# A change to a kernel

A Trainium2 kernel in raw Bass for eight cores. Each change is traced through the code before it is run; then its result is given, and at the end why.

## The kernel

This version passes the check below. Parts that the changes do not touch are left out, as marked.

~~~python
import numpy as np
from contextlib import ExitStack
import concourse.bass as bass
import concourse.mybir as mybir
from concourse.bass_utils import run_bass_kernel_spmd
F32 = mybir.dt.float32
BF16 = mybir.dt.bfloat16
AF = mybir.ActivationFunctionType
ALU = mybir.AluOpType
D = 1024
NCH = 8
H = 16
W = 128
WPS = 32
STW = 4
EPS = 1e-5
NEG = -1.0e30
NP = 3
NT = 4
NM = 8
NR = 5
def build_program(n_windows=64):
    assert n_windows % STW == 0
    NW = n_windows
    NST = NW // STW
    TOK = NW * W
    nc = bass.Bass("TRN2", target_bir_lowering=False)
    x_h = nc.dram_tensor("x", [TOK, D], F32, kind="ExternalInput").ap()
    xt_h = nc.dram_tensor("xt", [NST, 128, NCH, STW * W], F32, kind="ExternalInput").ap()
    wq_h = nc.dram_tensor("Wq", [D, D], F32, kind="ExternalInput").ap()
    wk_h = nc.dram_tensor("Wk", [D, D], F32, kind="ExternalInput").ap()
    wv_h = nc.dram_tensor("Wv", [D, D], F32, kind="ExternalInput").ap()
    wo_h = nc.dram_tensor("Wo", [D, D], F32, kind="ExternalInput").ap()
    wft_h = nc.dram_tensor("WfT", [D, D], F32, kind="ExternalInput").ap()
    bq_h = nc.dram_tensor("bq", [128, NCH], F32, kind="ExternalInput").ap()
    bk_h = nc.dram_tensor("bk", [128, NCH], F32, kind="ExternalInput").ap()
    bv_h = nc.dram_tensor("bv", [128, NCH], F32, kind="ExternalInput").ap()
    bo_h = nc.dram_tensor("bo", [D], F32, kind="ExternalInput").ap()
    bf_h = nc.dram_tensor("bf", [D], F32, kind="ExternalInput").ap()
    vrt_h = nc.dram_tensor("VrT", [32, D], F32, kind="ExternalInput").ap()
    ct_h = nc.dram_tensor("CT", [32, D], F32, kind="ExternalInput").ap()
    out_h = nc.dram_tensor("out", [TOK, D], F32, kind="ExternalOutput").ap()
    ctx = ExitStack()
    def S(*a):
        return ctx.enter_context(nc.sbuf_tensor(*a))
    def P(*a):
        return ctx.enter_context(nc.psum_tensor(*a))
    def sem(name):
        return ctx.enter_context(nc.semaphore(name))
# ... lines 50 to 53 left out
    wt = S("wt", [128, NCH, D], BF16)
# ... lines 55 to 61 left out
    xT = S("xT", [128, 2, NCH, STW * W], BF16)
    qT = S("qT", [128, 2, NCH, STW * W], BF16)
    kT = S("kT", [128, NCH, 2 * STW * W], BF16)
    v_sb = S("v_sb", [128, 2 * STW, D], BF16)
    ms = S("ms", [128, NM, 2 * W], F32)
    pr = S("pr", [128, NP, D], BF16)
    pT = S("pT", [128, NT, NCH, W], BF16)
    ao = S("ao", [128, D], BF16)
    aoT = S("aoT", [128, NCH, W], BF16)
    bo_bc = S("bo_bc", [128, D], F32)
    x2b = S("x2b", [128, D], BF16)
    x2T = S("x2T", [128, NCH, W], BF16)
    res = S("res", [128, NR, D], F32)
    mneg = S("mneg", [128, 2, H], F32)
    sums = S("sums", [128, 2, H], F32)
    rec = S("rec", [128, 2, H], F32)
    bst = S("bst", [128, 2, 2, 2, 6], F32)
    mv = S("mv", [128, 2, 2, 2], F32)
    negm = S("negm", [128, 2, 2, 1], F32)
    lnv = S("lnv", [128, 2, 2, 1], F32)
    rstd = S("rstd", [128, 2, 2, 1], F32)
    nmr = S("nmr", [128, 2, 2, 1], F32)
    raw = [w[:].rearrange("p c f -> p (c f)").bitcast(F32)[:, i * D:(i + 1) * D]
           for w in (wt, wo) for i in range(4)]
    ct = xT[0:32, 0, 4:6, :].rearrange("p c f -> p (c f)")
    vrt = xT[0:32, 0, 6:8, :].rearrange("p c f -> p (c f)")
    bvx = x2T
    wf_st = [v_sb[:, i:i + 2, :].rearrange("p a f -> p (a f)").bitcast(F32) for i in (4, 6)]
    wf_st += [res[:, 3, :], res[:, 4, :]]
    dn = [P(f"dn{i}", [128, 512], F32) for i in range(4)]
    sh = [P(f"sh{i}", [128, 512], F32) for i in range(4)]
    all8 = dn + sh
    s_const = sem("s_const")
    s_zero = sem("s_zero")
    s_bias = sem("s_bias")
    s_raw = [sem(f"s_raw{i}") for i in range(8)]
    s_ca = sem("s_ca")
    s_cd = sem("s_cd")
    s_cp = sem("s_cp")
    s_p = sem("s_p")
    s_pa = sem("s_pa")
    s_pd = sem("s_pd")
    s_cv = sem("s_cv")
    s_bf = sem("s_bf")
    s_bo = sem("s_bo")
# ... lines 107 to 109 left out
    s_dense = sem("s_dense")
# ... lines 111 to 122 left out
    s_x2b = sem("s_x2b")
    s_x2t = sem("s_x2t")
    s_x2 = sem("s_x2")
    s_y1p = sem("s_y1p")
    s_y2p = sem("s_y2p")
    s_out = sem("s_out")
    s_res = [sem(f"s_res{i}") for i in range(NR)]
    s_st = [sem(f"s_st{i}") for i in range(NR)]
    def first(w):
        return w % WPS == 0
    chunks = []
# ... lines 134 to 137 left out
    place = {c: i for i, c in enumerate(chunks)}
    def home(i):
        return i % 8 if i < 28 else i % 4
    def landed(i):
        return 16 * (i // 8 + 1 if i < 28 else 4 + (i - 28) // 4 + 1)
    def cast_from(i):
        kind, c = chunks[i]
        if kind in "xy":
            return xt_h["xy".index(kind), :, 2 * c:2 * c + 2, :].rearrange("p c f -> p (c f)")
        return {"q": wq_h, "k": wk_h, "v": wv_h, "o": wo_h}[kind][c * 128:(c + 1) * 128, :]
    def cast_to(i):
        kind, c = chunks[i]
        if kind in "xy":
            return xT[:, "xy".index(kind), 2 * c:2 * c + 2, :].rearrange("p c f -> p (c f)")
        return {"q": wq, "k": wk, "v": wv, "o": wo}[kind][:, c, :]
    def wait_cast(e, i):
        if i >= 28:
            e.wait_ge(s_cp, i - 27)
        else:
            e.wait_ge(s_cd if i % 2 == 0 else s_ca, i // 2 + 1)
    def quad_banks(j):
        return sh[0:2] if j in (0, 3) else sh[2:4]
    number, evicted_by, nth = {}, {}, {}
    by_number = []
    def count(g, engine):
        number[g] = len(by_number)
        by_number.append(g)
        evicted_by[g] = engine
        nth[g] = 1 + sum(1 for o in by_number[:-1] if evicted_by[o] is engine)
    def qkv_group(st, i):
        if i < 16:
            return ("QK"[i % 2], st, i // 2)
        return ("V", st, (i - 16) // 2, (i - 16) % 2)
    def qkv_groups(s, a, b):
        st = s // STW + 1
        if st >= NST:
            return []
        return [qkv_group(st, 6 * (s % STW) + i) for i in range(a, b)]
    def fold_chunks(s, place):
        return {(1, 3): [0], (1, 4): [1], (1, 5): [2], (1, 6): [3],
                (2, 1): [4], (2, 2): [5], (2, 3): [6], (2, 4): [7]}.get((s, place), [])
    def wo_first(s):
        return s >= NW - STW
    def count_qkv(g):
        count(g, "DVE" if g[0] == "K" or (g[0] == "V" and g[3] == 1) else "ACT")
    def count_fold(s, place):
        for c in fold_chunks(s, place):
            count(("E", c, 0), "DVE")
            count(("E", c, 1), "DVE")
    for s in range(NW + 2):
        for g in qkv_groups(s, 0, 2):
# ... lines 189 to 193 left out
        for g in qkv_groups(s, 3, 4):
            count_qkv(g)
        count_fold(s, 3)
        for g in qkv_groups(s, 4, 6):
            count_qkv(g)
        count_fold(s, 4)
        if s >= 2 and not wo_first(s):
            count(("WF", s - 2, 0), "DVE")
            count(("WF", s - 2, 1), "DVE")
        count_fold(s, 5)
        if s == 1:
            count(("B", 0), "DVE")
            count(("B", 1), "DVE")
        if 1 <= s <= NW:
            count(("WO", s - 1, 0), "DVE")
            count(("WO", s - 1, 1), "DVE")
        if s >= 2 and wo_first(s):
            count(("WF", s - 2, 0), "DVE")
            count(("WF", s - 2, 1), "DVE")
        count_fold(s, 6)
    with ctx:
        block = ctx.enter_context(nc.Block())
        @block.sync
        def _(e):
            def load_chunk(i):
                if i >= 5:
                    e.wait_ge(s_raw[home(i - 5)], landed(i - 5))
                if i >= 28:
                    wait_cast(e, i - 4)
                elif i >= 8:
                    wait_cast(e, i - 8)
                e.dma_start(out=raw[home(i)], in_=cast_from(i)).then_inc(s_raw[home(i)], 16)
            for i in range(36):
                load_chunk(i)
                if i == 9:
                    for src, dst in [(bq_h, bqc), (bk_h, bkc), (bv_h, bvc)]:
                        e.dma_start(out=dst[:], in_=src[:, :]).then_inc(s_bias, 16)
            e.dma_start(out=res[:, 0, :], in_=x_h[0:W, :]).then_inc(s_res[0], 16)
            e.dma_start(out=bo_bc[:], in_=bo_h.rearrange("(o f) -> o f", o=1).broadcast_to([128, D])
                        ).then_inc(s_bo, 16)
            def load_wf(c):
                if c >= 4:
                    e.wait_ge(s_dd, nth["E", c - 4, 1])
                e.dma_start(out=wf_st[c % 4], in_=wft_h[c * 128:(c + 1) * 128, :]).then_inc(s_wf[c % 4], 16)
            def transpose_p(n):
                e.wait_ge(s_e, 4 * (n + 1))
                if n >= NT:
                    e.wait_ge(s_av, (n - NT) // 2 + 1)
                e.dma_start_transpose(pT[:, n % NT], pr[:, n % NP, :]).then_inc(s_pt[n % NT], 16)
            def transpose_x2(w):
                e.wait_ge(s_x2b, w + 1)
                if w >= 1:
                    e.wait_ge(s_dense, number["WF", w - 1, 1] + 1)
                e.dma_start_transpose(x2T[:], x2b[:]).then_inc(s_x2t, 16)
            for s in range(NW + 3):
                if s >= 3:
                    w = s - 3
                    e.wait_ge(s_out, w + 1)
                    e.dma_start(out=out_h[w * W:(w + 1) * W, :], in_=res[:, w % NR, :]
                                ).then_inc(s_st[w % NR], 16)
                if 2 <= s <= NW + 1 and not wo_first(s - 1):
                    transpose_x2(s - 2)
                if s == 2:
                    load_wf(6)
                    load_wf(7)
                if s < NW:
                    transpose_p(4 * s)
                if s == 0:
                    load_chunk(36)
                    load_chunk(37)
                if 1 <= s <= NW:
                    w = s - 1
                    e.wait_ge(s_ao, 2 * w + 2)
                    if w >= 1:
                        e.wait_ge(s_dense, number["WO", w - 1, 1] + 1)
                    e.dma_start_transpose(aoT[:], ao[:]).then_inc(s_aot, 16)
                if s < NW:
                    transpose_p(4 * s + 1)
                if s == 0:
                    load_chunk(38)
                    load_chunk(39)
                if s + 1 < NW:
                    w = s + 1
                    if w >= NR:
                        e.wait_ge(s_st[w % NR], 16 * (w // NR))
                    elif w >= 3:
                        e.wait_ge(s_dd, nth["E", w + 3, 1])
                    e.dma_start(out=res[:, w % NR, :], in_=x_h[w * W:(w + 1) * W, :]
                                ).then_inc(s_res[w % NR], 16)
                if s < NW:
                    transpose_p(4 * s + 2)
                if s == 1:
                    load_wf(4)
                if s < NW:
                    transpose_p(4 * s + 3)
                if s == 0:
                    for c in range(4):
                        load_wf(c)
                if s == 1:
                    load_wf(5)
                if 1 <= s <= NW and wo_first(s):
                    transpose_x2(s - 1)
            for i in range(NR):
                e.wait_ge(s_st[i], 16 * ((NW - 1 - i) // NR + 1))
        @block.tensor
        def _(e):
            def free_bank(g):
                n = number[g]
                if n >= 4:
                    o = by_number[n - 4]
                    e.wait_ge(s_da if evicted_by[o] == "ACT" else s_dd, nth[o])
                return dn[n % 4]
            def project_q(st, co):
                bank = free_bank(("Q", st, co))
                for ci in range(NCH):
                    t = e.matmul(bank[:], wq[:, ci, co * 128:(co + 1) * 128], xT[:, st % 2, ci, :],
                                 start=(ci == 0), stop=(ci == NCH - 1))
                t.then_inc(s_dense, 1)
            def project_k(st, co):
                bank = free_bank(("K", st, co))
                for ci in range(NCH):
                    t = e.matmul(bank[:], wk[:, ci, co * 128:(co + 1) * 128], xT[:, st % 2, ci, :],
                                 start=(ci == 0), stop=(ci == NCH - 1))
                t.then_inc(s_dense, 1)
            def project_v(st, tc, half):
                bank = free_bank(("V", st, tc, half))
                for ci in range(NCH):
                    t = e.matmul(bank[:], xT[:, st % 2, ci, tc * W:(tc + 1) * W],
                                 wv[:, ci, half * 512:(half + 1) * 512],
                                 start=(ci == 0), stop=(ci == NCH - 1))
                t.then_inc(s_dense, 1)
            def project(s, a, b):
                for g in qkv_groups(s, a, b):
                    if s % STW == 0 and a == 0 and g[0] == "Q":
                        if g[1] == 1:
                            wait_cast(e, place["y", 3])
                        else:
                            e.wait_ge(s_xt[g[1] % 2], 64 * ((g[1] - 2) // 2 + 1))
                    if g[0] == "Q":
                        project_q(g[1], g[2])
                    elif g[0] == "K":
                        project_k(g[1], g[2])
                    else:
                        project_v(g[1], g[2], g[3])
            def fold(s, place):
                for c in fold_chunks(s, place):
                    if c == 0:
                        e.wait_ge(s_cv, 32)
                    for half in range(2):
                        bank = free_bank(("E", c, half))
                        e.matmul(bank[:], vrt[:, c * 128:(c + 1) * 128],
                                 ct[:, half * 512:(half + 1) * 512], start=True, stop=True
                                 ).then_inc(s_dense, 1)
            def scores(w, j):
                sc = quad_banks(j)
                if w % STW == 0 and w > 0 and j == 0:
                    e.wait_ge(s_da, nth["Q", w // STW, NCH - 1])
                    e.wait_ge(s_dd, nth["K", w // STW, NCH - 1])
                if w == 0 and j == 0:
                    e.wait_ge(s_pa, 12)
                    e.wait_ge(s_pd, 12)
                if j == 0 and w > 0:
                    e.wait_ge(s_t, H * w)
                elif j == 2:
                    e.wait_ge(s_t, H * w + 8)
                elif j == 3 and w > 0:
                    e.wait_ge(s_ao, 2 * w)
                elif j == 3:
                    e.wait_ge(s_t, 4)
                for hp in range(2):
                    co = 2 * j + hp
                    at = 256 * hp
                    cur = (w % 8) * W
                    for r in range(2):
                        rows = slice(64 * r, 64 * r + 64)
                        q_sl = qT[rows, (w // STW) % 2, co, (w % STW) * W:(w % STW + 1) * W]
                        if first(w):
                            e.matmul(sc[r][:, at + W:at + 2 * W], q_sl, kT[rows, co, cur:cur + W],
                                     start=True, stop=True).then_inc(s_s, 1)
                        elif w % 8 == 0:
                            e.matmul(sc[r][:, at:at + W], q_sl, kT[rows, co, 7 * W:8 * W],
                                     start=True, stop=True)
                            e.matmul(sc[r][:, at + W:at + 2 * W], q_sl, kT[rows, co, cur:cur + W],
                                     start=True, stop=True).then_inc(s_s, 1)
                        else:
                            e.matmul(sc[r][:, at:at + 2 * W], q_sl, kT[rows, co, cur - W:cur + W],
                                     start=True, stop=True).then_inc(s_s, 1)
            def attend(w):
                e.wait_ge(s_t, H * (w + 1) + 4 if w + 1 < NW else H * NW)
                if w % STW == 0 and w > 0:
                    e.wait_ge(s_da, nth["V", w // STW, 3, 0])
                    e.wait_ge(s_dd, nth["V", w // STW, 3, 1])
                for b in range(2):
                    for j in range(2 * b, 2 * b + 2):
# ... lines 388 to 400 left out
            def ffn(w):
                if w == 0:
                    e.wait_ge(s_dd, nth["E", 7, 1])
                e.wait_ge(s_x2t, 16 * (w + 1))
                for half in range(2):
                    bank = free_bank(("WF", w, half))
                    for ci in range(NCH):
                        t = e.matmul(bank[:], x2T[:, ci, :], wt[:, ci, half * 512:(half + 1) * 512],
                                     start=(ci == 0), stop=(ci == NCH - 1))
                    t.then_inc(s_dense, 1)
            def out_proj(w):
                e.wait_ge(s_aot, 16 * (w + 1))
                for half in range(2):
                    bank = free_bank(("WO", w, half))
                    for ci in range(NCH):
                        t = e.matmul(bank[:], aoT[:, ci, :], wo[:, ci, half * 512:(half + 1) * 512],
                                     start=(ci == 0), stop=(ci == NCH - 1))
                    t.then_inc(s_dense, 1)
            for m in range(3):
                for ci in range(NCH):
                    if m == 0 and ci % 2 == 0:
                        wait_cast(e, place["x", ci // 2])
                    wait_cast(e, place["qkv"[m], ci])
                    for b in range(8):
                        if m > 0 and ci == 0:
                            e.wait_ge(s_pa if b % 2 == 0 else s_pd, 4 * (m - 1) + b // 2 + 1)
                        if m < 2:
                            t = e.matmul(all8[b][:], (wq, wk)[m][:, ci, b * 128:(b + 1) * 128],
# ... lines 429 to 434 left out
                        if ci == NCH - 1:
                            t.then_inc(s_p, 1)
            for s in range(NW + 2):
                if s < NW:
# ... lines 439 to 447 left out
                fold(s, 3)
                if s < NW:
                    scores(s, 2)
                    scores(s, 3)
                project(s, 4, 6)
                fold(s, 4)
                if s >= 2 and not wo_first(s):
                    ffn(s - 2)
                fold(s, 5)
                if s == 1:
                    e.wait_ge(s_bvx, 1)
                    wait_cast(e, place["o", 7])
                    for half in range(2):
                        bank = free_bank(("B", half))
                        for ci in range(NCH):
                            t = e.matmul(bank[:], bvx[:, ci, :], wo[:, ci, half * 512:(half + 1) * 512],
                                         start=(ci == 0), stop=(ci == NCH - 1))
                        t.then_inc(s_dense, 1)
                if 1 <= s <= NW:
                    out_proj(s - 1)
                if s >= 2 and wo_first(s):
                    ffn(s - 2)
                fold(s, 6)
        @block.scalar
        def _(e):
            def evict_q(st, co):
                g = ("Q", st, co)
                e.wait_ge(s_dense, number[g] + 1)
                e.activation(qT[:, st % 2, co, :], dn[number[g] % 4][:], AF.Identity,
                             bias=bqc[:, co:co + 1], scale=1.0).then_inc(s_da, 1)
            def evict_v(st, tc):
                g = ("V", st, tc, 0)
                e.wait_ge(s_dense, number[g] + 1)
                e.copy(v_sb[:, (st * STW + tc) % 8, 0:512], dn[number[g] % 4][:]).then_inc(s_da, 1)
            def evict_first(m):
                for b in range(0, 8, 2):
                    e.wait_ge(s_p, 8 * m + b + 1)
                    if m == 0:
                        if b == 0:
                            e.wait_ge(s_bias, 48)
                        e.activation(qT[:, 0, b, :], all8[b][:], AF.Identity, bias=bqc[:, b:b + 1],
                                     scale=1.0).then_inc(s_pa, 1)
                    elif m == 1:
                        e.activation(kT[:, b, 0:STW * W], all8[b][:], AF.Identity,
                                     bias=bkc[:, b:b + 1], scale=1.0).then_inc(s_pa, 1)
                    else:
                        e.copy(v_sb[:, b // 2, 0:512], all8[b][:]).then_inc(s_pa, 1)
            def evict(s, a, b):
                for g in qkv_groups(s, a, b):
                    if g[0] == "Q":
                        evict_q(g[1], g[2])
                    elif g[0] == "V" and g[3] == 0:
                        evict_v(g[1], g[2])
            def exps(w, j):
                n = 4 * w + j
                lo = W if first(w) else 0
                if n >= NP:
                    m = n - NP
                    e.wait_ge(s_pt[m % NT], 16 * (m // NT + 1))
                if j == 0 and w >= 2:
                    e.wait_ge(s_rec, w - 1)
                for hh in range(4):
                    h = 4 * j + hh
                    i = H * w + h
                    e.wait_ge(s_t, i + 1)
                    e.activation(pr[:, n % NP, 256 * hh + lo:256 * hh + 256], ms[:, i % NM, lo:2 * W],
                                 AF.Exp, bias=mneg[:, w % 2, h:h + 1], scale=-1.0,
                                 accum_out=sums[:, w % 2, h:h + 1]).then_inc(s_e, 1)
            def norm_factors(k, w, s_read, read):
                p = w % 2
                if w >= 2:
                    e.wait_ge(s_read, read)
                e.wait_ge(s_bn[k], 4 * w + 3)
                e.activation(lnv[:, k, p, :], mv[:, k, p, 1:2], AF.Ln, bias=eps_c[:], scale=1.0
                             ).then_inc(s_rs[k], 1)
                e.wait_ge(s_rs[k], 3 * w + 1)
                e.activation(rstd[:, k, p, :], lnv[:, k, p, :], AF.Exp, scale=-0.5).then_inc(s_rs[k], 1)
                e.wait_ge(s_rs[k], 3 * w + 2)
                e.wait_ge(s_bn[k], 4 * w + 4)
                e.activation(nmr[:, k, p, :], negm[:, k, p, :], AF.Identity, scale=rstd[:, k, p, :]
                             ).then_inc(s_rs[k], 1)
            def first_norm(w):
                norm_factors(0, w, s_x2, w - 1)
                if w >= 1:
                    e.wait_ge(s_x2t, 16 * w)
                e.wait_ge(s_rs[0], 3 * w + 3)
                e.activation(x2b[:], res[:, w % NR, :], AF.Identity, bias=nmr[:, 0, w % 2, :],
                             scale=rstd[:, 0, w % 2, :]).then_inc(s_x2b, 1)
            for i in range(1, 28, 2):
                e.wait_ge(s_raw[home(i)], landed(i))
                e.copy(cast_to(i), raw[home(i)]).then_inc(s_ca, 1)
                if chunks[i] == ("k", 1):
                    evict_first(0)
                if chunks[i] == ("v", 1):
                    evict_first(1)
            evict_first(2)
            e.wait_ge(s_const, 2)
            e.wait_ge(s_zero, 1)
            for s in range(NW + 2):
                if 2 <= s <= NW + 1 and not wo_first(s - 1):
                    first_norm(s - 2)
                if s < NW:
                    exps(s, 0)
                evict(s, 0, 2)
                if s < NW:
                    exps(s, 1)
                evict(s, 2, 4)
                if s < NW:
                    exps(s, 2)
                evict(s, 4, 6)
                if s < NW:
                    exps(s, 3)
                if 1 <= s <= NW and wo_first(s):
                    first_norm(s - 1)
                if s >= 2:
                    norm_factors(1, s - 2, s_out, s - 3)
        @block.vector
        def _(e):
            def evict_k(st, co):
                g = ("K", st, co)
                at = (st % 2) * STW * W
                e.wait_ge(s_dense, number[g] + 1)
                e.tensor_scalar(out=kT[:, co, at:at + STW * W], in0=dn[number[g] % 4][:],
                                scalar1=bkc[:, co:co + 1], scalar2=None, op0=ALU.add
                                ).then_inc(s_dd, 1)
            def evict_v(st, tc):
                g = ("V", st, tc, 1)
                e.wait_ge(s_dense, number[g] + 1)
                e.tensor_copy(out=v_sb[:, (st * STW + tc) % 8, 512:1024], in_=dn[number[g] % 4][:]
                              ).then_inc(s_dd, 1)
            def evict(s, a, b):
                for g in qkv_groups(s, a, b):
                    if g[0] == "K":
                        evict_k(g[1], g[2])
                    elif g[0] == "V" and g[3] == 1:
                        evict_v(g[1], g[2])
            def evict_first(m):
                for b in range(1, 8, 2):
                    e.wait_ge(s_p, 8 * m + b + 1)
                    if m == 0:
                        if b == 1:
                            e.wait_ge(s_bias, 48)
                        e.tensor_scalar(out=qT[:, 0, b, :], in0=all8[b][:], scalar1=bqc[:, b:b + 1],
                                        scalar2=None, op0=ALU.add).then_inc(s_pd, 1)
                    elif m == 1:
                        e.tensor_scalar(out=kT[:, b, 0:STW * W], in0=all8[b][:],
                                        scalar1=bkc[:, b:b + 1], scalar2=None, op0=ALU.add
                                        ).then_inc(s_pd, 1)
                    else:
                        e.tensor_copy(out=v_sb[:, b // 2, 512:1024], in_=all8[b][:]).then_inc(s_pd, 1)
            def fold(s, place):
                for c in fold_chunks(s, place):
                    if c == 0:
                        e.wait_ge(s_cp, 12)
                    e.wait_ge(s_wf[c % 4], 16 * (c // 4 + 1))
                    for half in range(2):
                        g = ("E", c, half)
                        hs = slice(half * 512, (half + 1) * 512)
                        e.wait_ge(s_dense, number[g] + 1)
                        e.tensor_tensor(out=wt[:, c, hs], in0=dn[number[g] % 4][:],
                                        in1=wf_st[c % 4][:, hs], op=ALU.add).then_inc(s_dd, 1)
            def mask_max(w, j):
                n = 4 * w + j
                lo = W if first(w) else 0
                e.wait_ge(s_s, 4 * n + 4)
                for hh in range(4):
                    h = 4 * j + hh
                    i = H * w + h
                    if i >= NM:
                        e.wait_ge(s_e, i - NM + 1)
                    at = 256 * (hh // 2)
                    e.tensor_tensor_reduce(
                        out=ms[:, i % NM, lo:2 * W], in0=quad_banks(j)[hh % 2][:, at + lo:at + 2 * W],
                        in1=mask[:, lo:2 * W], scale=-0.125, scalar=3.0e38, op0=ALU.add, op1=ALU.min,
                        accum_out=mneg[:, w % 2, h:h + 1]).then_inc(s_t, 1)
            def normalise(w):
# ... lines 624 to 628 left out
                for b in range(2):
                    e.wait_ge(s_av, 2 * w + b + 1)
                    e.tensor_tensor(
# ... lines 632 to 634 left out
                        op=ALU.mult).then_inc(s_ao, 1)
            def add_and_stats(k, w, kind, s_pre):
                p = w % 2
                y = res[:, w % NR, :]
                e.wait_ge(s_pre, w + 1)
                for half in range(2):
                    g = (kind, w, half)
                    hs = slice(half * 512, (half + 1) * 512)
                    e.wait_ge(s_dense, number[g] + 1)
                    e.scalar_tensor_tensor(out=y[:, hs], in0=dn[number[g] % 4][:], scalar=1.0,
                                           in1=y[:, hs], op0=ALU.mult, op1=ALU.add).then_inc(s_dd, 1)
                for half in range(2):
                    e.wait_ge(s_dd, nth[kind, w, half])
                    e.bn_stats(bst[:, k, p, half, :], y[:, half * 512:(half + 1) * 512]
                               ).then_inc(s_bn[k], 1)
                e.wait_ge(s_bn[k], 4 * w + 2)
                if w >= 2:
                    e.wait_ge(s_rs[k], 3 * (w - 2) + 3)
                e.bn_aggr(mv[:, k, p, :], bst[:, k, p, :, :]).then_inc(s_bn[k], 1)
                e.wait_ge(s_bn[k], 4 * w + 3)
                e.tensor_scalar(out=negm[:, k, p, :], in0=mv[:, k, p, 0:1], scalar1=-1.0, scalar2=None,
                                op0=ALU.mult).then_inc(s_bn[k], 1)
            for i in range(0, 28, 2):
                e.wait_ge(s_raw[home(i)], landed(i))
                e.tensor_copy(out=cast_to(i), in_=raw[home(i)]).then_inc(s_cd, 1)
                if chunks[i] == ("q", 6):
                    e.memset(pr[:], 0.0).then_inc(s_zero, 1)
                    e.wait_ge(s_bias, 48)
                    e.tensor_copy(out=bvx[:], in_=bvc[:].unsqueeze(2).broadcast_to([128, NCH, W])
                                  ).then_inc(s_bvx, 1)
                if chunks[i] == ("k", 0):
                    evict_first(0)
                if chunks[i] == ("v", 0):
                    evict_first(1)
            evict_first(2)
            e.wait_ge(s_const, 3)
            for s in range(NW + 2):
                if s < NW:
                    mask_max(s, 0)
                    mask_max(s, 1)
                evict(s, 0, 2)
# ... lines 676 to 680 left out
                fold(s, 3)
                if s < NW:
                    mask_max(s, 2)
                    mask_max(s, 3)
                evict(s, 4, 6)
                fold(s, 4)
                if s >= 2 and not wo_first(s):
                    add_and_stats(1, s - 2, "WF", s_y2p)
                fold(s, 5)
                if s == 1:
                    e.wait_ge(s_bo, 16)
                    for half in range(2):
                        g = ("B", half)
                        hs = slice(half * 512, (half + 1) * 512)
                        e.wait_ge(s_dense, number[g] + 1)
                        e.tensor_tensor(out=bcomb_bc[:, hs], in0=dn[number[g] % 4][:],
                                        in1=bo_bc[:, hs], op=ALU.add).then_inc(s_dd, 1)
                if 1 <= s <= NW:
                    add_and_stats(0, s - 1, "WO", s_y1p)
                if s >= 2 and wo_first(s):
                    add_and_stats(1, s - 2, "WF", s_y2p)
                fold(s, 6)
        @block.gpsimd
        def _(e):
            e.memset(mask[:], 0.0).then_inc(s_const, 1)
            e.memset(eps_c[:], EPS).then_inc(s_const, 1)
            e.wait_ge(s_const, 2)
            e.affine_select(out=mask[:, W:2 * W], in_=mask[:, W:2 * W], compare_op=ALU.is_ge, fill=NEG,
                            base=0, pattern=[[-1, 128]], channel_multiplier=1).then_inc(s_const, 1)
            for i in range(28, 40):
                if chunks[i] == ("o", 0):
                    wait_cast(e, place["v", 2])
                    wait_cast(e, place["v", 3])
                e.wait_ge(s_raw[home(i)], landed(i))
                e.tensor_copy(out=cast_to(i), in_=raw[home(i)]).then_inc(s_cp, 1)
            e.wait_ge(s_p, 24)
            e.dma_start(out=ct, in_=ct_h[:, :]).then_inc(s_cv, 16)
            e.dma_start(out=vrt, in_=vrt_h[:, :]).then_inc(s_cv, 16)
            e.dma_start(out=bffn_bc[:], in_=bf_h.rearrange("(o f) -> o f", o=1).broadcast_to([128, D])
                        ).then_inc(s_bf, 16)
            def load_x(st, i):
                e.dma_start(out=xT[:, st % 2, 2 * i:2 * i + 2, :], in_=xt_h[st, :, 2 * i:2 * i + 2, :]
                            ).then_inc(s_xt[st % 2], 16)
            def second_input(w):
                y = res[:, w % NR, :]
                e.wait_ge(s_x2b, w + 1)
                e.tensor_scalar(out=y, in0=y, scalar1=rstd[:, 0, w % 2, :], scalar2=nmr[:, 0, w % 2, :],
                                op0=ALU.mult, op1=ALU.add).then_inc(s_x2, 1)
                e.wait_ge(s_x2, w + 1)
                e.tensor_tensor(out=y, in0=y, in1=bffn_bc[:], op=ALU.add).then_inc(s_y2p, 1)
            for s in range(NW + 2):
                st = s // STW + 2
                if st < NST:
                    if s % STW == 0 and s > 0:
                        e.wait_ge(s_dense, number["V", st - 2, 3, 1] + 1)
                    if s == 3:
                        e.wait_ge(s_dense, number["E", 7, 1] + 1)
                        load_x(st, 2)
                    if s != 2:
                        load_x(st, s % STW)
                if s == 2:
                    e.wait_ge(s_bf, 16)
                if 2 <= s <= NW + 1 and not wo_first(s - 1):
                    second_input(s - 2)
                if s < NW:
                    y = res[:, s % NR, :]
                    if s == 1:
                        e.wait_ge(s_dd, nth["B", 1])
                        e.wait_ge(s_res[0], 16)
                        e.tensor_tensor(out=res[:, 0, :], in0=res[:, 0, :], in1=bcomb_bc[:], op=ALU.add
                                        ).then_inc(s_y1p, 1)
                    if s >= 1:
                        e.wait_ge(s_res[s % NR], 16 * (s // NR + 1))
                        e.tensor_tensor(out=y, in0=y, in1=bcomb_bc[:], op=ALU.add).then_inc(s_y1p, 1)
                if 1 <= s <= NW and wo_first(s):
                    second_input(s - 1)
                if 2 <= s <= NW + 1:
                    w = s - 2
                    y = res[:, w % NR, :]
                    e.wait_ge(s_rs[1], 3 * w + 3)
                    e.tensor_scalar(out=y, in0=y, scalar1=rstd[:, 1, w % 2, :], scalar2=nmr[:, 1, w % 2, :],
                                    op0=ALU.mult, op1=ALU.add).then_inc(s_out, 1)
    mybir.codegen_inst_isa_subclasses(nc)
    return nc
def kernel(L0_attn_x, L0_attn_Wq, L0_attn_bq, L0_attn_Wk, L0_attn_bk,
           L0_attn_Wv, L0_attn_bv, L0_attn_Wo, L0_attn_bo,
           L0_ffn_W, L0_ffn_b, L0_ffn_V_r, L0_ffn_C):
    x = np.ascontiguousarray(np.asarray(L0_attn_x, dtype=np.float32))
    B, SL, DM = x.shape
# ... lines 770 to 773 left out
    def columns(b):
        return np.ascontiguousarray(np.asarray(b, np.float32).reshape(NCH, 128).T)
# ... lines 776 to 796 left out
    res = run_bass_kernel_spmd(nc, in_maps, core_ids=list(range(n_cores)))
# ... lines 798 to 801 left out
~~~

## The check

Each version is built for the chip and then run in the instruction-level simulator with its race detector on. The run must end, and the outputs must be finite and agree with the reference within bounds. A version can fail by a data race, a semaphore race, a deadlock, NaN or inf, wrong values, a read of memory that it has not written, or a refusal by the build. The simulator fills memory that was never written with NaN and refuses most reads of bytes that still belong to an earlier tile. The race detector takes semaphore waits and drains, with what follows from them, as order. Queue order serves between TensorE's matmuls and transposes, except in the row-tile case below; on another engine it does not order a compute instruction's write after an earlier compute instruction's read, whatever the distance. It also counts as data races, when nothing orders them, two engines on one PSUM bank and 32-partition quadrant, reads included; two matmuls from different row tiles of one tiling mode into one bank and quadrant; and two Pool instructions in which different Q7 cores both read or both write the same 16 partitions, the cores being counted from each operand's start partition. A wait on an engine's compute instruction covers its earlier compute instructions. Most reads of SBUF or PSUM bytes last written under another tensor's name are refused, padding included.

## Change 1, to the kernel above

~~~diff
--- before.py
+++ after.py
@@ -69,6 +69,8 @@
     ao = S("ao", [128, D], BF16)
     aoT = S("aoT", [128, NCH, W], BF16)
     bo_bc = S("bo_bc", [128, D], F32)
+    vrt = S("vrt", [32, D], BF16)
+    ct = S("ct", [32, D], BF16)
     x2b = S("x2b", [128, D], BF16)
     x2T = S("x2T", [128, NCH, W], BF16)
     res = S("res", [128, NR, D], F32)
@@ -83,9 +85,8 @@
     nmr = S("nmr", [128, 2, 2, 1], F32)
     raw = [w[:].rearrange("p c f -> p (c f)").bitcast(F32)[:, i * D:(i + 1) * D]
            for w in (wt, wo) for i in range(4)]
-    ct = xT[0:32, 0, 4:6, :].rearrange("p c f -> p (c f)")
-    vrt = xT[0:32, 0, 6:8, :].rearrange("p c f -> p (c f)")
     bvx = x2T
+    x2T_tail = xT[:, 0, 0:2, :].rearrange("p c f -> p (c f)").rearrange("p (c f) -> p c f", f=W)
     wf_st = [v_sb[:, i:i + 2, :].rearrange("p a f -> p (a f)").bitcast(F32) for i in (4, 6)]
     wf_st += [res[:, 3, :], res[:, 4, :]]
     dn = [P(f"dn{i}", [128, 512], F32) for i in range(4)]
@@ -151,10 +152,12 @@
             return xT[:, "xy".index(kind), 2 * c:2 * c + 2, :].rearrange("p c f -> p (c f)")
         return {"q": wq, "k": wk, "v": wv, "o": wo}[kind][:, c, :]
     def wait_cast(e, i):
-        if i >= 28:
-            e.wait_ge(s_cp, i - 27)
+        if i >= 32:
+            e.wait_ge(s_cp, i - 31)
         else:
             e.wait_ge(s_cd if i % 2 == 0 else s_ca, i // 2 + 1)
+    def x2T_of(w):
+        return x2T_tail if w >= TAIL - 2 and w % 2 == 1 else x2T
     def quad_banks(j):
         return sh[0:2] if j in (0, 3) else sh[2:4]
     number, evicted_by, nth = {}, {}, {}
@@ -174,10 +177,15 @@
             return []
         return [qkv_group(st, 6 * (s % STW) + i) for i in range(a, b)]
     def fold_chunks(s, place):
-        return {(1, 3): [0], (1, 4): [1], (1, 5): [2], (1, 6): [3],
-                (2, 1): [4], (2, 2): [5], (2, 3): [6], (2, 4): [7]}.get((s, place), [])
-    def wo_first(s):
-        return s >= NW - STW
+        return {(1, 5): [0], (1, 6): [1], (2, 1): [2, 3], (2, 2): [4], (2, 3): [5, 6],
+                (2, 4): [7]}.get((s, place), [])
+    TAIL = NW - STW
+    def ffn_of(s):
+        if s < TAIL:
+            return [s - 2] if s >= 2 else []
+        if s == TAIL:
+            return []
+        return [s - 3] if s <= NW else [s - 3, s - 2]
     def count_qkv(g):
         count(g, "DVE" if g[0] == "K" or (g[0] == "V" and g[3] == 1) else "ACT")
     def count_fold(s, place):
@@ -197,9 +205,9 @@
         for g in qkv_groups(s, 4, 6):
             count_qkv(g)
         count_fold(s, 4)
-        if s >= 2 and not wo_first(s):
-            count(("WF", s - 2, 0), "DVE")
-            count(("WF", s - 2, 1), "DVE")
+        for w in ffn_of(s):
+            count(("WF", w, 0), "DVE")
+            count(("WF", w, 1), "DVE")
         count_fold(s, 5)
         if s == 1:
             count(("B", 0), "DVE")
@@ -207,30 +215,24 @@
         if 1 <= s <= NW:
             count(("WO", s - 1, 0), "DVE")
             count(("WO", s - 1, 1), "DVE")
-        if s >= 2 and wo_first(s):
-            count(("WF", s - 2, 0), "DVE")
-            count(("WF", s - 2, 1), "DVE")
         count_fold(s, 6)
     with ctx:
         block = ctx.enter_context(nc.Block())
         @block.sync
         def _(e):
             def load_chunk(i):
-                if i >= 5:
-                    e.wait_ge(s_raw[home(i - 5)], landed(i - 5))
+                if i >= 3:
+                    e.wait_ge(s_raw[home(i - 3)], landed(i - 3))
                 if i >= 28:
                     wait_cast(e, i - 4)
                 elif i >= 8:
                     wait_cast(e, i - 8)
                 e.dma_start(out=raw[home(i)], in_=cast_from(i)).then_inc(s_raw[home(i)], 16)
-            for i in range(36):
+            for i in range(34):
                 load_chunk(i)
                 if i == 9:
                     for src, dst in [(bq_h, bqc), (bk_h, bkc), (bv_h, bvc)]:
                         e.dma_start(out=dst[:], in_=src[:, :]).then_inc(s_bias, 16)
-            e.dma_start(out=res[:, 0, :], in_=x_h[0:W, :]).then_inc(s_res[0], 16)
-            e.dma_start(out=bo_bc[:], in_=bo_h.rearrange("(o f) -> o f", o=1).broadcast_to([128, D])
-                        ).then_inc(s_bo, 16)
             def load_wf(c):
                 if c >= 4:
                     e.wait_ge(s_dd, nth["E", c - 4, 1])
@@ -242,25 +244,29 @@
                 e.dma_start_transpose(pT[:, n % NT], pr[:, n % NP, :]).then_inc(s_pt[n % NT], 16)
             def transpose_x2(w):
                 e.wait_ge(s_x2b, w + 1)
-                if w >= 1:
+                if w >= TAIL - 1:
+                    e.wait_ge(s_dense, number["WF", w - 2, 1] + 1)
+                elif w >= 1:
                     e.wait_ge(s_dense, number["WF", w - 1, 1] + 1)
-                e.dma_start_transpose(x2T[:], x2b[:]).then_inc(s_x2t, 16)
+                e.dma_start_transpose(x2T_of(w)[:, :, :], x2b[:]).then_inc(s_x2t, 16)
             for s in range(NW + 3):
-                if s >= 3:
-                    w = s - 3
+                for w in ffn_of(s - 1):
                     e.wait_ge(s_out, w + 1)
                     e.dma_start(out=out_h[w * W:(w + 1) * W, :], in_=res[:, w % NR, :]
                                 ).then_inc(s_st[w % NR], 16)
-                if 2 <= s <= NW + 1 and not wo_first(s - 1):
+                if 2 <= s <= NW + 1:
                     transpose_x2(s - 2)
+                if s == 2:
+                    load_wf(5)
+                if s < NW:
+                    transpose_p(4 * s)
                 if s == 2:
                     load_wf(6)
                     load_wf(7)
-                if s < NW:
-                    transpose_p(4 * s)
                 if s == 0:
+                    load_chunk(34)
+                    load_chunk(35)
                     load_chunk(36)
-                    load_chunk(37)
                 if 1 <= s <= NW:
                     w = s - 1
                     e.wait_ge(s_ao, 2 * w + 2)
@@ -270,8 +276,12 @@
                 if s < NW:
                     transpose_p(4 * s + 1)
                 if s == 0:
+                    load_chunk(37)
                     load_chunk(38)
                     load_chunk(39)
+                    e.dma_start(out=res[:, 0, :], in_=x_h[0:W, :]).then_inc(s_res[0], 16)
+                    e.dma_start(out=bo_bc[:], in_=bo_h.rearrange("(o f) -> o f", o=1).broadcast_to(
+                        [128, D])).then_inc(s_bo, 16)
                 if s + 1 < NW:
                     w = s + 1
                     if w >= NR:
@@ -282,17 +292,15 @@
                                 ).then_inc(s_res[w % NR], 16)
                 if s < NW:
                     transpose_p(4 * s + 2)
-                if s == 1:
-                    load_wf(4)
                 if s < NW:
                     transpose_p(4 * s + 3)
                 if s == 0:
-                    for c in range(4):
-                        load_wf(c)
+                    load_wf(0)
+                    load_wf(1)
                 if s == 1:
-                    load_wf(5)
-                if 1 <= s <= NW and wo_first(s):
-                    transpose_x2(s - 1)
+                    load_wf(2)
+                    load_wf(3)
+                    load_wf(4)
             for i in range(NR):
                 e.wait_ge(s_st[i], 16 * ((NW - 1 - i) // NR + 1))
         @block.tensor
@@ -326,6 +334,7 @@
                 for g in qkv_groups(s, a, b):
                     if s % STW == 0 and a == 0 and g[0] == "Q":
                         if g[1] == 1:
+                            wait_cast(e, place["y", 2])
                             wait_cast(e, place["y", 3])
                         else:
                             e.wait_ge(s_xt[g[1] % 2], 64 * ((g[1] - 2) // 2 + 1))
@@ -405,7 +414,7 @@
                 for half in range(2):
                     bank = free_bank(("WF", w, half))
                     for ci in range(NCH):
-                        t = e.matmul(bank[:], x2T[:, ci, :], wt[:, ci, half * 512:(half + 1) * 512],
+                        t = e.matmul(bank[:], x2T_of(w)[:, ci, :], wt[:, ci, half * 512:(half + 1) * 512],
                                      start=(ci == 0), stop=(ci == NCH - 1))
                     t.then_inc(s_dense, 1)
             def out_proj(w):
@@ -451,8 +460,8 @@
                     scores(s, 3)
                 project(s, 4, 6)
                 fold(s, 4)
-                if s >= 2 and not wo_first(s):
-                    ffn(s - 2)
+                for w in ffn_of(s):
+                    ffn(w)
                 fold(s, 5)
                 if s == 1:
                     e.wait_ge(s_bvx, 1)
@@ -465,8 +474,6 @@
                         t.then_inc(s_dense, 1)
                 if 1 <= s <= NW:
                     out_proj(s - 1)
-                if s >= 2 and wo_first(s):
-                    ffn(s - 2)
                 fold(s, 6)
         @block.scalar
         def _(e):
@@ -533,18 +540,19 @@
                 e.wait_ge(s_rs[0], 3 * w + 3)
                 e.activation(x2b[:], res[:, w % NR, :], AF.Identity, bias=nmr[:, 0, w % 2, :],
                              scale=rstd[:, 0, w % 2, :]).then_inc(s_x2b, 1)
-            for i in range(1, 28, 2):
+            for i in range(1, 32, 2):
+                if i == 29:
+                    evict_first(2)
                 e.wait_ge(s_raw[home(i)], landed(i))
                 e.copy(cast_to(i), raw[home(i)]).then_inc(s_ca, 1)
                 if chunks[i] == ("k", 1):
                     evict_first(0)
                 if chunks[i] == ("v", 1):
                     evict_first(1)
-            evict_first(2)
             e.wait_ge(s_const, 2)
             e.wait_ge(s_zero, 1)
             for s in range(NW + 2):
-                if 2 <= s <= NW + 1 and not wo_first(s - 1):
+                if 2 <= s <= NW + 1:
                     first_norm(s - 2)
                 if s < NW:
                     exps(s, 0)
@@ -557,10 +565,8 @@
                 evict(s, 4, 6)
                 if s < NW:
                     exps(s, 3)
-                if 1 <= s <= NW and wo_first(s):
-                    first_norm(s - 1)
-                if s >= 2:
-                    norm_factors(1, s - 2, s_out, s - 3)
+                for w in ffn_of(s):
+                    norm_factors(1, w, s_out, w - 1)
         @block.vector
         def _(e):
             def evict_k(st, co):
@@ -598,7 +604,7 @@
             def fold(s, place):
                 for c in fold_chunks(s, place):
                     if c == 0:
-                        e.wait_ge(s_cp, 12)
+                        e.wait_ge(s_cp, 8)
                     e.wait_ge(s_wf[c % 4], 16 * (c // 4 + 1))
                     for half in range(2):
                         g = ("E", c, half)
@@ -654,7 +660,9 @@
                 e.wait_ge(s_bn[k], 4 * w + 3)
                 e.tensor_scalar(out=negm[:, k, p, :], in0=mv[:, k, p, 0:1], scalar1=-1.0, scalar2=None,
                                 op0=ALU.mult).then_inc(s_bn[k], 1)
-            for i in range(0, 28, 2):
+            for i in range(0, 32, 2):
+                if i == 28:
+                    evict_first(2)
                 e.wait_ge(s_raw[home(i)], landed(i))
                 e.tensor_copy(out=cast_to(i), in_=raw[home(i)]).then_inc(s_cd, 1)
                 if chunks[i] == ("q", 6):
@@ -666,7 +674,6 @@
                     evict_first(0)
                 if chunks[i] == ("v", 0):
                     evict_first(1)
-            evict_first(2)
             e.wait_ge(s_const, 3)
             for s in range(NW + 2):
                 if s < NW:
@@ -684,8 +691,8 @@
                     mask_max(s, 3)
                 evict(s, 4, 6)
                 fold(s, 4)
-                if s >= 2 and not wo_first(s):
-                    add_and_stats(1, s - 2, "WF", s_y2p)
+                for w in ffn_of(s):
+                    add_and_stats(1, w, "WF", s_y2p)
                 fold(s, 5)
                 if s == 1:
                     e.wait_ge(s_bo, 16)
@@ -697,8 +704,6 @@
                                         in1=bo_bc[:, hs], op=ALU.add).then_inc(s_dd, 1)
                 if 1 <= s <= NW:
                     add_and_stats(0, s - 1, "WO", s_y1p)
-                if s >= 2 and wo_first(s):
-                    add_and_stats(1, s - 2, "WF", s_y2p)
                 fold(s, 6)
         @block.gpsimd
         def _(e):
@@ -707,15 +712,13 @@
             e.wait_ge(s_const, 2)
             e.affine_select(out=mask[:, W:2 * W], in_=mask[:, W:2 * W], compare_op=ALU.is_ge, fill=NEG,
                             base=0, pattern=[[-1, 128]], channel_multiplier=1).then_inc(s_const, 1)
-            for i in range(28, 40):
-                if chunks[i] == ("o", 0):
-                    wait_cast(e, place["v", 2])
-                    wait_cast(e, place["v", 3])
+            e.dma_start(out=ct[:], in_=ct_h[:, :]).then_inc(s_cv, 16)
+            e.dma_start(out=vrt[:], in_=vrt_h[:, :]).then_inc(s_cv, 16)
+            wait_cast(e, place["v", 2])
+            wait_cast(e, place["v", 3])
+            for i in range(32, 40):
                 e.wait_ge(s_raw[home(i)], landed(i))
                 e.tensor_copy(out=cast_to(i), in_=raw[home(i)]).then_inc(s_cp, 1)
-            e.wait_ge(s_p, 24)
-            e.dma_start(out=ct, in_=ct_h[:, :]).then_inc(s_cv, 16)
-            e.dma_start(out=vrt, in_=vrt_h[:, :]).then_inc(s_cv, 16)
             e.dma_start(out=bffn_bc[:], in_=bf_h.rearrange("(o f) -> o f", o=1).broadcast_to([128, D])
                         ).then_inc(s_bf, 16)
             def load_x(st, i):
@@ -731,16 +734,14 @@
             for s in range(NW + 2):
                 st = s // STW + 2
                 if st < NST:
-                    if s % STW == 0 and s > 0:
+                    if s == 0:
+                        e.wait_ge(s_p, 24)
+                    elif s % STW == 0:
                         e.wait_ge(s_dense, number["V", st - 2, 3, 1] + 1)
-                    if s == 3:
-                        e.wait_ge(s_dense, number["E", 7, 1] + 1)
-                        load_x(st, 2)
-                    if s != 2:
-                        load_x(st, s % STW)
+                    load_x(st, s % STW)
                 if s == 2:
                     e.wait_ge(s_bf, 16)
-                if 2 <= s <= NW + 1 and not wo_first(s - 1):
+                if 2 <= s <= NW + 1:
                     second_input(s - 2)
                 if s < NW:
                     y = res[:, s % NR, :]
@@ -752,10 +753,7 @@
                     if s >= 1:
                         e.wait_ge(s_res[s % NR], 16 * (s // NR + 1))
                         e.tensor_tensor(out=y, in0=y, in1=bcomb_bc[:], op=ALU.add).then_inc(s_y1p, 1)
-                if 1 <= s <= NW and wo_first(s):
-                    second_input(s - 1)
-                if 2 <= s <= NW + 1:
-                    w = s - 2
+                for w in ffn_of(s):
                     y = res[:, w % NR, :]
                     e.wait_ge(s_rs[1], 3 * w + 3)
                     e.tensor_scalar(out=y, in0=y, scalar1=rstd[:, 1, w % 2, :], scalar2=nmr[:, 1, w % 2, :],
~~~

### Trace

1. Hunks in order.
- `vrt`, `ct` become own [32, D] BF16 tensors. `x2T_tail` is a [128, 8, 128] view of `xT[:, 0, 0:2, :]`.
- `wait_cast` counts `s_cp` from chunk 32. `x2T_of(w)` picks the tail view. `fold_chunks` is re-placed. `ffn_of` replaces `wo_first`, in the counts and on all engines.
- Sync: three loads in flight; 34 chunks up front; the `res[0]`, `bo_bc` and `load_wf` loads move; new waits in `transpose_x2`; stores follow `ffn_of(s - 1)`.
- PE: also waits for chunk y2; `ffn` reads `x2T_of(w)`.
- ACT and DVE: cast chunks 28..31, with `evict_first(2)` before 29 and 28; the fold waits `s_cp` 8.
- Pool: casts 32..39; `ct`/`vrt` DMAs first; `load_x` one chunk per window after `s_p` 24.

2. Space. The five weights take 81,920 bytes; xT, qT, kT, v_sb 65,536; ms 8,192; pr 6,144; pT 8,192; ao, aoT, x2b, x2T 8,192; bo_bc 4,096; res 20,480; statistics 672. That is 203,424. The biases and eps take about 100, a float32 mask 1,024. `bcomb_bc` and `bffn_bc` are declared in left-out lines: 4,096 together in BF16, 8,192 in F32. The new tensors add 4,096, since a 32-partition tensor still reserves its bytes everywhere. The result is 212,740 or 216,836 against about 212,992 (224 KiB less 16 KiB, as the Trainium skill's SBUF page gives it). BF16 fits by a small margin; F32 does not. Printed hints favour BF16: `bffn_bc` is loaded on gpsimd, the queue that can cast, while `bo_bc` goes on sync; and `bcomb_bc` is separate from F32 `bo_bc`, pointless at equal dtype. This stays open in part.

3. Chunk casts. The constants imply x, q, k, v in 0..27, y in 28..31, o in 32..39. ACT's cast 31 brings `s_ca` to 16 = 31//2+1; DVE's cast 30 brings `s_cd` to 16. Pool's cast 39 brings `s_cp` to 8, which matches `e.wait_ge(s_cp, 8)`. Load 32 into raw[0] waits cast 28; load 36 waits `s_cp` 1. Slots hold.

4. Can `evict_first(2)` before casts 28/29 block? It needs PE's V pass, hence casts up to 27; ACT has done 27 and DVE 26 by then. Load 28 waits only on cast 24 and landing 25. Loads 32 and 33 wait on casts 28 and 29, before sync reaches `transpose_p(0)`. There is no cycle.

5. Does PE see all of y? `place["y", 2]` is 30 on `s_cd`, y3 is 31 on `s_ca`; y0 and y1 are earlier on the same engines. Both waits are needed and both are present.

6. Pool writes `wo`, whose raw slots 4..7 last held chunks 20..23. `wait_cast` of v2 and v3 (22, 23) covers 20 and 21. Sync issues loads 34..39 inside s=0 after `transpose_p(0)`, which needs ACT and DVE but no Pool cast.

7. `ct`/`vrt`: two casting DMAs on gpsimd, legal there, give `s_cv` 32, and PE waits 32 at c == 0. Both are written in full under their own names before the read.

8. `load_x` at s=0 writes `xT[:, 0, 0:2]`. The old block's `s_p` 24 wait now stands right before it, covering the last readers in the V pass. Windows 0..3 load four chunks, so `s_xt[0]` is 64 when s=4 waits for 64. The removed E7 wait protected the old aliases only.

9. Folds. E0 at (1,5), E1 at (1,6), E2 and E3 at (2,1), E4 at (2,2), E5 and E6 at (2,3), E7 at (2,4). Loads 0 and 1 are issued at s=0; 2, 3, 4 at the end of s=1; 5 early in s=2; 6 and 7 after `transpose_p(8)`. Load 4 needs E0, 5 needs E1, 6 and 7 need E2 and E3, all placed earlier. `transpose_p(8)` needs only `mask_max(2,0)`, ahead of fold(2,1). The res[3] load waits E6, whose input has been issued. No cycle appears.

10. Does staging in `v_sb[:, 4:6]` survive until E4 reads it? V(1,0,0) is at s=2, projection positions 4..6, right after E5.0, E5.1, E6.0, E6.1. Its bank wait is for group n-4 = E5.0, later than E4 on DVE. ACT's overwrite of slot 4 is therefore ordered after the read. Slots 6 and 7 are written at s=3, past E5. This closes through `free_bank`.

11. `ffn_of` with NW=64, TAIL=60: s=59 gives 57, s=60 nothing, s=61..64 give 58..61, s=65 gives 62 and 63. Each window occurs once, and counting, PE and DVE share the order: fold 4, WF, fold 5, B, WO, fold 6. At s=65 the four WF groups take four banks, each with its n-4 wait.

12. Tail buffers. w=59, 61, 63 use `x2T_tail`; w=58, 60, 62 use x2T. w=58 waits WF 57. w=60 waits WF 58, the last x2T reader. w=61 waits WF 59. The first tail write, w=59, waits WF 57 at s=59; PE read `xT[:, 0]` last for st=14 at s=52..55, and no load_x for st=16 exists. Thus old reads and loads are ordered before it, and the bytes stay under the name xT.

13. x2b has one buffer: `first_norm(w)` waits `s_x2t` 16*w, so two x2 transposes never share the count in flight. `dma_start_transpose` stays on sync alone.

14. Statistics in the tail: `norm_factors(1, 63)` waits `s_out` 62, made by Pool at s=64; DVE for w=63 waits ACT's window 61 of s=64. Both precede s=65.

15. res in the tail: at s=62 sync stores 58 after `s_out` 59 (Pool at s=61), then loads 63 after `s_st[3]`. Pool's s=61 needs sync only through s=61. Stores 62 and 63 go at s=66, inside `range(NW + 3)`.

16. attend, normalise and some fold call sites are left out; the change does not touch them.

17. The orderings all close. The riskiest new access is the transpose into `xT[:, 0, 0:2]`, closed by `e.wait_ge(s_dense, number["WF", w - 2, 1] + 1)`. The remaining doubt is the 4 KiB of new space, which fits if the hidden bias tensors are BF16, as the hints indicate. The forecast is a pass, with a build refusal as the alternative.

Verdict before the run: it passes the check (chance of passing: 77 in 100).

### Result

The version passed the check.

## Why change 1 passed

A near version failed with a data race:

~~~text
RaceCondition: Single-core race (core 0)
WRITE(x2b) without proper synchronization with prior op READ(x2b) which is PE instruction #397, but this WRITE is only synchronized with PE instructions through #370.
Prior Instruction I-2055 :  PE Matmult out=[dt.float32@dn2_set:[[512, 128], [1, 512]]] in=[dt.bfloat16@x2b_set:[[1024, 32], [1, 512]], dt.bfloat16@vrt_set+256:[[1024, 32], [1, 128]]] start_tensor_calc=True stop_tensor_calc=True tile_size=(32, 128) tile_position=(0, 0)  update:S[s_dense]++1
[cut]
~~~

From that version to this one:

~~~diff
--- before.py
+++ after.py
@@ -71,4 +71,5 @@
     bo_bc = S("bo_bc", [128, D], F32)
     vrt = S("vrt", [32, D], BF16)
+    ct = S("ct", [32, D], BF16)
     x2b = S("x2b", [128, D], BF16)
     x2T = S("x2T", [128, NCH, W], BF16)
@@ -85,5 +86,4 @@
     raw = [w[:].rearrange("p c f -> p (c f)").bitcast(F32)[:, i * D:(i + 1) * D]
            for w in (wt, wo) for i in range(4)]
-    ct = x2b[0:32, :]
     bvx = x2T
     x2T_tail = xT[:, 0, 0:2, :].rearrange("p c f -> p (c f)").rearrange("p (c f) -> p c f", f=W)
@@ -713,5 +713,5 @@
             e.affine_select(out=mask[:, W:2 * W], in_=mask[:, W:2 * W], compare_op=ALU.is_ge, fill=NEG,
                             base=0, pattern=[[-1, 128]], channel_multiplier=1).then_inc(s_const, 1)
-            e.dma_start(out=ct, in_=ct_h[:, :]).then_inc(s_cv, 16)
+            e.dma_start(out=ct[:], in_=ct_h[:, :]).then_inc(s_cv, 16)
             e.dma_start(out=vrt[:], in_=vrt_h[:, :]).then_inc(s_cv, 16)
             wait_cast(e, place["v", 2])
~~~

The near version set `ct = x2b[0:32, :]`, while `first_norm(w)` writes all of `x2b`. Window 0's write stands at the start of ACT's s=2. Its waits reach PE only through the first norm's statistics, hence the WO groups of s=1. Fold E1 follows those groups on PE, and folds E2 to E7 read `ct` during s=2, so nothing orders those reads before the write.

The message names exactly this: a write of `x2b` against PE's read in #397, with order only through #370. Its operands name E2's first half, placed at (2, 1): `vrt_set+256` is c = 2, and `x2b_set` without an offset is half 0. The counts agree. If #370 is the last WO matmul, two E1 matmuls, eight for scores and sixteen for two projections bring E2.0 to #397. E2.0's group number is 22, so its bank is dn2, as printed. The fold's call site is left out, so the recount of #397 assumes its place; the reading of the operands does not.

Here `ct = S("ct", [32, D], BF16)` gives the operand its own bytes, written once by `e.dma_start(out=ct[:], in_=ct_h[:, :])`; PE's `s_cv` wait of 32 orders that write before the reads. The deciding rule, from the message: a write must be synchronised with earlier reads on another engine. In the kernel before the change, `ct` lay in `xT`, and the wait on `number["E", 7, 1] + 1` held its overwriting load back.

On a chip. No chip run of this version is shown, and a pass in the simulator leaves that open.

The trace in hindsight. Step 7 decided the case: `ct` is written "under their own names" before PE reads it, and no other instruction uses those bytes. The trace did not weigh `x2b` as an alternative home, and called the tail transpose the riskiest access; its order in step 12 also holds. One statement in step 9 is false: `transpose_p(8)` does not need "only `mask_max(2,0)`". It also waits `s_av` for 3, which is PE's attend of window 1, and the exps it waits for stand behind `first_norm(0)` on ACT. The conclusion that no cycle appears still holds, as the pass shows.

Step 2 guessed the left-out dtypes of the two bias tensors. The pass settles that the version fits, so by step 2's sum they are not F32. Steps 3 to 6 inferred the chunk order from constants because its lines are left out; steps 9 and 16 rest on left-out fold call sites, and step 16 on attend and normalise too.

To carry over. When a constant operand's storage is moved, list every later writer of those bytes against the operand's last read; a buffer idle at the start, such as `x2b`, may be rewritten while later folds still read it.
